# A change to a kernel

A Trainium2 kernel in raw Bass. Each change is traced through the code before it is run; then its result is given, and at the end why.

## The inputs

The reference program's inputs, by name, type and shape:

~~~text
L0_attn_hidden_states: float32 [1, 2048, 256]
L0_attn_w_qkv: float32 [768, 256]
L0_attn_w_o: float32 [256, 256]
L0_ffn_Wg: float32 [16, 256]
L0_ffn_balance_bias: float32 [16]
L0_ffn_W1: float32 [16, 256, 128]
L0_ffn_W2: float32 [16, 128, 256]
L1_attn_W: float32 [256, 768]
L1_attn_b: float32 [768]
L1_ffn_w_router: float32 [256, 16]
L1_ffn_we1: float32 [16, 256, 128]
L1_ffn_we3: float32 [16, 256, 128]
L1_ffn_we2: float32 [16, 128, 256]
L1_ffn_ws1: float32 [256, 512]
L1_ffn_ws3: float32 [256, 512]
L1_ffn_ws2: float32 [512, 256]
~~~

## The kernel

This version passes the check below. Parts that the changes do not touch are left out, as marked.

~~~python
from contextlib import ExitStack
import concourse.bass as bass
from concourse import mybir
ALU = mybir.AluOpType
ACT = mybir.ActivationFunctionType
F32 = mybir.dt.float32
BF16 = mybir.dt.bfloat16
I32 = mybir.dt.int32
U32 = mybir.dt.uint32
AX_X = mybir.AxisListType.X
P = 128
S = 2048
D = 256
T = S // P
KH = D // P
CH = 512
C = S // CH
TC = CH // P
NH = 16
HD = D // NH
HG = 4
NG = NH // HG
# ... lines 23 to 25 left out
TOP0, TOP1 = 2, 4
# ... lines 27 to 29 left out
XW = D + 2
# ... lines 31 to 38 left out
Q_PART = [0, 0, 0, 1, 1, 2]
K_PART = [0, 1, 2, 0, 1, 0]
TERMS = len(Q_PART)
# ... lines 42 to 44 left out
class Steps:
    def __init__(self, eng, sem):
        self.eng, self.sem, self.n = eng, sem, 0
# ... lines 48 to 50 left out
    def sync(self):
        self.eng.wait_ge(self.sem, self.n)
    def then(self, instruction):
        self(instruction)
        self.sync()
# ... lines 56 to 58 left out
    def sb(self, name, shape, dt=F32):
        return self.ctx.enter_context(self.nc.sbuf_tensor(name, shape, dt))
    def ps(self, name, shape, dt=F32):
        return self.ctx.enter_context(self.nc.psum_tensor(name, shape, dt))
    def sem(self, name):
        return self.ctx.enter_context(self.nc.semaphore(name))
# ... lines 65 to 101 left out
def route(dve, step, r, scores, top, tiles, eps, factor, masks_ready, ranks_ready, ranks, slots_ready, ranks_read=None, ended_free=None):
# ... lines 103 to 124 left out
    step(dve.scalar_tensor_tensor(r["weight"][:, :, 0:top], best[:, :, 0:top], factor,
                                  r["sum"][:, :].unsqueeze(2).to_broadcast([P, T, top]), ALU.mult, ALU.mult))
# ... lines 127 to 129 left out
    count, before, total, rank = r["count"], r["before"], r["total"], r["ps_rank"]
# ... lines 131 to 162 left out
    for k in range(top):
# ... lines 164 to 166 left out
        step.then(dve.tensor_reduce(r["slotf"][:, k, :], r["any"][:, :, :], AX_X, ALU.add))
        dve.tensor_copy(r["slot"][:, k, :], r["slotf"][:, k, :]).then_inc(slots_ready, 1)
# ... lines 169 to 179 left out
def route_ranks(pe, r, masks_ready):
    pe.wait_ge(masks_ready, 1)
    flat = r["any16"][:, :, :].rearrange("p i e -> p (i e)")
# ... lines 183 to 189 left out
        mm = pe.matmul(r["ps_counts"][c], r["ones16"][:, :], r["hots_flat"][c][:, k, :], start=(k == 0), stop=(k == TOP1 - 1))
    return mm
def chunk_best(dve, step, r, c, logits, masks_ready):
# ... lines 193 to 200 left out
    dve.tensor_tensor(r["hots"][c], r["argf"][:, cs, 0:TOP1].rearrange("p i k -> p k i").unsqueeze(3).to_broadcast(
        [P, TOP1, TC, E]), r["iota_e"].unsqueeze(1).to_broadcast([P, TOP1, TC, E]), ALU.is_equal).then_inc(masks_ready, 1)
def chunk_slots(dve, step, r, c, ranks_ready, slots_ready):
# ... lines 204 to 216 left out
    step.then(dve.tensor_reduce(r["slotf"][:, :, cs], r["placed"], AX_X, ALU.add))
    dve.tensor_copy(r["slot"][:, :, cs], r["slotf"][:, :, cs]).then_inc(slots_ready, 1)
def choice_margins(dve, r, margins_ready):
    best = r["best"]
    dve.tensor_tensor(r["weight"][:, :, :], best[:, :, 0:TOP1], best[:, :, 0:1].to_broadcast([P, T, TOP1]),
                      ALU.subtract).then_inc(margins_ready, 1)
# ... lines 223 to 226 left out
    step(dve.scalar_tensor_tensor(r["weight"][:, :, :], r["weight"][:, :, :], factor,
                                  r["sum"][:, :].unsqueeze(2).to_broadcast([P, T, TOP1]), ALU.mult, ALU.mult))
def region_ends(dve, r, pads_ready):
    dve.tensor_copy(r["pad_row"][:, :], r["start"][0:1, C - 1, :, TC]).then_inc(pads_ready, 1)
def tile_tables(dve, step, r, tiles):
    total, ended, tilef = r["total"][0:1, :], r["ended"][:, 0:tiles, :], r["tilef"][:, 0:tiles]
    step.then(dve.scalar_tensor_tensor(total, r["start"][0:1, C - 1, :, TC], float(P - 1), r["given"][0:1, 0, :, 0],
# ... lines 234 to 238 left out
    step(dve.tensor_scalar(total, total, -float(P), float(CAP), ALU.mult, ALU.add))
# ... lines 240 to 244 left out
    step.then(dve.tensor_scalar(tilef, tilef, float(E - 1), None, ALU.min))
# ... lines 246 to 249 left out
    step.then(dve.tensor_reduce(tilef, ended, AX_X, ALU.add))
    step.then(dve.scalar_tensor_tensor(tilef, r["iota_t"][0:1, 0:tiles], float(P), tilef, ALU.mult, ALU.add))
# ... lines 252 to 259 stand in the diff
    for t in range(TERMS):
        src = m.qk_parts[Q_PART[t], g * HG * HD:(g + 1) * HG * HD, c * CH:(c + 1) * CH]
        eng.dma_start(m.qs[c][t * HD:(t + 1) * HD, :, :], src.rearrange("(h d) t -> d h t", d=HD)).then_inc(done, 16)
def parts_written(eng, m, n):
    eng.wait_ge(m.parts_out[n % len(m.parts_out)], 16 * (n // len(m.parts_out) + 1))
def load_first_group(eng, m, c):
    for n in range(4 * c, 4 * c + 4):
        parts_written(eng, m, n)
    load_keys(eng, m, 0, slice(c * CH, (c + 1) * CH), m.first_in[c])
    load_queries(eng, m, 0, c, m.first_in[c])
# ... lines 270 to 272 left out
def clear(eng, m, buf, first, last, done):
    width = buf.shape[1]
    for at in range(first, last, CLEAR):
        n = min(CLEAR, last - at)
        eng.dma_start(buf.rearrange("(j p) d -> p j d", p=P)[:, at:at + n, :],
                      m.zeros[:, 0:width].unsqueeze(1).to_broadcast([P, n, width])).then_inc(done, 16)
def common(nc, m):
    m.x = m.sb("x_res", [P, T, D])
    m.ident = m.sb("ident", [P, P])
# ... lines 282 to 293 left out
    masks = m.sb("masks", [P, TOP1 + 1, T, E])
    m.r = {
        "best": m.sb("best", [P, T, 8]), "arg": m.sb("arg", [P, T, 8], U32), "argf": m.sb("argf", [P, T, 8]),
        "hot": masks[:, 0:TOP1, :, :], "any": masks[:, TOP1, :, :], "any16": m.sb("any16", [P, T, E], BF16),
        "sum": m.sb("top_sum", [P, T]), "weight": m.sb("weight", [P, T, TOP1]),
        "count": m.sb("count", [P, E, T]), "before": m.sb("before", [P, E, T]), "total": m.sb("total", [P, E]),
        "total_i": m.sb("total_i", [P, E], I32), "end": m.sb("end", [P, E]),
        "slotf": m.sb("slotf", [P, TOP1, T]), "slot": m.sb("slot", [P, TOP1, T], U32),
        "ended": masks[0:1, :, :, :].rearrange("p k i e -> p (k i e)")[:, 0:NT1 * E].rearrange("p (t e) -> p t e", e=E),
        "tilef": m.sb("tilef", [1, NT1]), "tile_e": m.sb("tile_e", [1, EPAD + NT1 + 3 * EPAD], I32),
        "iota_e": m.iota_f[:, 0:E].unsqueeze(1), "iota_t": m.iota_f, "ones_e": m.ones_f[:, 0:E],
# ... lines 305 to 311 stand in the diff
    m.xd0 = m.scratch("xd0", [NT0 * P, D])
    m.xd1 = m.scratch("xd1", [E * CAP + P, XW])
    m.yd0 = m.scratch("yd0", [NT0 * P, D])
    m.yd1 = m.scratch("yd1", [YRING * P + S * TOP1, D])
    m.qk_parts = m.scratch("qk_parts", [PARTS, 2 * D, S], BF16)
# ... lines 317 to 343 left out
    for n, pair in enumerate(pairs):
# ... lines 345 to 365 left out
def attention_plan():
# ... lines 367 to 380 left out
    at = {"exp": 0, "pv": 0, "row": 0, "moe": 0, "turn": 0, "out": 0, "sum": 0, "values": False}
# ... lines 382 to 387 left out
    def run_pe(cost, after, values=False):
# ... lines 389 to 392 left out
    def bank():
# ... lines 394 to 413 left out
    def before_moe():
        if at["moe"] == len(moe) or at["exp"] < moe[at["moe"]][0]:
            return None
        _, name, j = moe[at["moe"]]
# ... lines 418 to 476 left out
    def place_moe(after):
        _, name, j = moe[at["moe"]]
# ... lines 479 to 507 left out
    before = {"exp": before_exp, "pv": before_pv, "row": before_row, "moe": before_moe}
# ... lines 509 to 514 left out
    while True:
        while at["sum"] < len(closing) and at["moe"] == len(moe) and at["exp"] >= closing[at["sum"]][0]:
# ... lines 517 to 519 left out
        late = at["exp"] < len(exps) and upto[at["row"]] < pace[at["exp"]] - LAG
        alone = at["row"] == len(rows) and at["moe"] == len(moe)
        rank = {"exp": 1 if alone else 3 if busy[0] else 0, "pv": 2 if at["exp"] - 2 * at["pv"] < PV_LAG + 1 else 0.2,
# ... lines 523 to 531 left out
        _, kind, after = min(choices, key=lambda choice: choice[0])
        place[kind](after)
# ... lines 534 to 539 stand in the diff
MOMENTS_AT = (306, 313)
BEFORE_LAST = len(PROJECT_AT)
def with_shares(plan):
    exps = [u for u in plan if u[0] == "exp"]
    due, at, n = [], 0, 0
    for u in plan:
        if u[0] == "exp":
            at += 1
        elif u[0] == "pv":
            g, c, k, _ = exps[2 * u[1]][1:]
            if g % 2 and k == TC * (c + 1) - 1 and n + 1 < len(SHARES):
                assert SHARES[n] == (g // 2, c)
# ... lines 552 to 554 left out
    due += [(at, "project", i) for i, at in enumerate(PROJECT_AT)] + [(at, "moments", c) for c, at in enumerate(MOMENTS_AT)]
    due.sort(key=lambda step: step[0])
    out, at = [], 0
# ... lines 558 to 564 left out
SHARES = [(k, c) for k in range(2) for c in range(C)]
NOT_ROWS = ("exp", "pv", "sum", "fetch", "moments", *(name for name, _ in SHARE_STEPS))
def divisors_out(eng, m, g, c):
    k, half = g // 2, g % 2
    eng.wait_ge(m.o_copied, g * C + c + 1)
    for h in range(HG):
        eng.dma_start(m.den[k * C + c, (half * HG + h) * CH:(half * HG + h + 1) * CH].unsqueeze(0),
                      m.o_now[32 * h + HD:32 * h + HD + 1, :]).then_inc(m.o_moved, 16)
def heads_home(eng, m, g, c):
    k, half, cs = g // 2, g % 2, slice(c * CH, (c + 1) * CH)
    eng.wait_ge(m.o_copied, g * C + c + 1)
    for h in range(HG):
        home = (half * HG + h) * HD
        eng.dma_start(m.o_t[home:home + HD, 2 * k, cs], m.o_now[32 * h:32 * h + HD, :]).then_inc(m.o_moved, 16)
MOVES, SPREADS = 16 * 2 * HG, 16 * NH // 2
def gather_divisors(eng, m, n):
    k, c = SHARES[n]
    eng.wait_ge(m.o_moved, MOVES * ((2 * k + 1) * C + c + 1))
    eng.dma_start(m.divisor, m.den[n, :].rearrange("(p j) -> p j", p=P)).then_inc(m.o_hops, 16)
def return_divisors(eng, m, n):
    eng.wait_ge(m.inverted, n + 1)
    eng.dma_start(m.rec[n, :].rearrange("(p j) -> p j", p=P), m.divisor).then_inc(m.o_hops, 16)
def spread_divisors(eng, m, n):
    k, c = SHARES[n]
    eng.wait_ge(m.o_hops, 32 * n + 32)
# ... lines 590 to 592 left out
def invert_divisors(dve, m, n):
    dve.wait_ge(m.o_hops, 32 * n + 16)
    dve.reciprocal(m.divisor, m.divisor).then_inc(m.inverted, 1)
def share_heads(dve, m, n):
    k, c = SHARES[n]
    cs = slice(c * CH, (c + 1) * CH)
    dve.wait_ge(m.o_spread, SPREADS * (n + 1))
    dve.tensor_tensor(m.o_t[:, 2 * k, cs], m.o_t[:, 2 * k, cs], m.o_t[:, 2 * k + 1, cs], ALU.mult).then_inc(m.shared, 1)
def stage_first(nc, m, a):
# ... lines 602 to 608 left out
    with ExitStack() as ctx:
# ... lines 610 to 625 left out
        yg = l.sb("moe0_yg", [P, 2, TOP0, D])
        ps_st = [l.ps(f"ps_st{b}", [P, 2, CH]) for b in range(2)]
        NSM = ROW_BANKS
        ps_row = [l.ps(f"ps_row{b}", [P, CH]) for b in range(NSM)]
        ps_o = l.ps("ps_o", [P, CH])
# ... lines 631 to 636 left out
        xn, stat = m.xn, m.stat
# ... lines 638 to 651 left out
        xn_ready, t_done, xt_ready = l.sem("a_xn_ready"), l.sem("a_t_done"), l.sem("a_xt_ready")
# ... lines 653 to 658 left out
        k_in = [l.sem(f"b_k_in{b}") for b in range(2)]
        q_in = [l.sem(f"b_q_in{c}") for c in range(C)]
        rows_in = [l.sem(f"b_rows_in{b}") for b in range(2)]
        st_done, exp_done, pv_done = l.sem("b_st_done"), l.sem("b_exp_done"), l.sem("b_pv_done")
# ... lines 663 to 674 left out
        def last_pv(g, c):
            return (max(n for n, u in enumerate(exps) if u[1:3] == (g, c)) + 1) // 2
        def ends_pair(m):
            return exps[2 * m][3] == TC * (exps[2 * m][2] + 1) - 1
# ... lines 679 to 685 left out
        def rows_out(eng, n, c):
            eng.wait_ge(parts_ready, n + 1)
            for part in range(PARTS):
                eng.dma_start(qs[c][KROWS + part:KROWS + part + 1, :, :].rearrange("r h t -> r (h t)"),
                              max_parts[n % 2][:, part, :]).then_inc(rows_in[n % 2], 16)
        @block.sync
        def _(sp):
# ... lines 693 to 698 left out
            for n in range(4 * C):
                c, o = n // 4, n % 4
                sp.wait_ge(low_ready, n + 1)
                sp.dma_start(m.qk_parts[:, o * P:(o + 1) * P, c * CH:(c + 1) * CH].rearrange("r p t -> p r t"),
# ... lines 703 to 719 stand in the diff
                        load_queries(sp, m, g + 1, c, q_in[c])
                    if (g, c) != (NG - 1, C - 1):
                        divisors_out(sp, m, g, c)
                        heads_home(sp, m, g, c)
                elif u[0] == "gather":
                    if u[1] == 0:
                        sp.wait_ge(slots_ready, TOP0 + 1)
                        for k in range(KH):
                            sp.dma_start(m.wo[k], a["w_o_t"][k * P:(k + 1) * P, :]).then_inc(m.wo_in, 16)
                    gather_divisors(sp, m, u[1])
                elif u[0] == "return":
# ... lines 731 to 745 stand in the diff
                sp.wait_ge(rows_in[b], 16 * MDMA * len(turns) // 2)
        @block.gpsimd
        def _(pool):
# ... lines 749 to 751 left out
            step(pool.memset(m.ident[:, :], 0.0))
            step.sync()
            pool.memset(m.ones_f[:, :], 1.0).then_inc(zero_ready, 1)
            step(pool.affine_select(out=m.ident[:, :], in_=m.ident[:, :], compare_op=ALU.not_equal, fill=1.0,
# ... lines 756 to 784 left out
            def place_weights(j):
                if j == 0:
                    pool.wait_ge(m.moe0_w_in, 32)
                    pool.wait_ge(slots_ready, TOP0 + 1)
# ... lines 789 to 795 left out
                pool.tensor_copy(w1_now[:, :, :], m.w1[:, :, bass.ds(experts.pop(j), 1), :]).then_inc(w1_placed, 1)
            at = 0
            for u in plan:
                if u[0] == "exp":
                    _, g, c, k, _ = u
# ... lines 801 to 803 left out
                    if 0 <= sent < len(rows_to_send):
# ... lines 805 to 808 left out
                        pool.indirect_dma_start(
                            out=m.xd0, out_offset=bass.IndirectOffsetOnAxis(m.r["slot"][:, choice, i:i + 1], 0),
                            in_=m.xn[:, i, :], in_offset=None).then_inc(dispatched, 16)
                    if sent == len(rows_to_send):
                        pool.wait_ge(dispatched, 16 * TOP0 * T)
# ... lines 814 to 840 left out
                elif u[0] == "fetch":
# ... lines 842 to 845 left out
                    if i >= 2:
                        pool.wait_ge(summed, (i - 1) * TOP0)
# ... lines 848 to 852 left out
        def _(act):
            def copy_output(at):
                g, c = exps[at][1:3]
                act.wait_ge(pv_done, (at + 1) // 2)
                if (g, c) != (0, 0):
                    act.wait_ge(m.o_moved, MOVES * (g * C + c))
                act.copy(m.o_now, ps_o[:, :]).then_inc(m.o_copied, 1)
# ... lines 860 to 868 left out
            def turned_tokens(c):
                for i in range(c * TC, (c + 1) * TC):
                    act.wait_ge(t_done, i + 1)
                    act.copy(xt[:, :, i * P:(i + 1) * P], ps_t[i % 2]).then_inc(xt_ready, 1)
            def values_and_gate(c):
                for i in range(c * TC, (c + 1) * TC):
                    act.wait_ge(v_done, i + 1)
                    act.copy(m.v_all[:, i, :, 0:HD], ps_v[i % 2][:, 0:D].rearrange("p (h d) -> p h d", d=HD))
                    act.copy(scores[:, i, :], ps_v[i % 2][:, D:D + E]).then_inc(v_copied, 1)
# ... lines 878 to 881 left out
            def high(n):
# ... lines 883 to 885 left out
                act.copy(split[:, n % PB, 0, :], ps_qk[n % 2]).then_inc(high_ready, 1)
            def mid(n):
                act.wait_ge(rest_ready, n + 1)
                act.copy(split[:, n % PB, 1, :], rest[:, n % 2, :]).then_inc(mid_ready, 1)
# ... lines 890 to 924 left out
            for u in plan:
                if u[0] == "exp":
# ... lines 927 to 935 left out
                    if at >= NPB:
                        act.wait_ge(pv_done, (at - NPB) // 2 + 1)
# ... lines 938 to 942 left out
                elif u[0] == "h":
# ... lines 944 to 947 left out
                    bank = ps_row[row_of["h", j] % NSM]
                    act.activation(h_tanh[:, j % 2, :], bank[:, 0:P], ACT.Tanh, scale=0.5)
                    act.copy(h_copy[:, j % 2, :], bank[:, 0:P]).then_inc(h_used, 1)
        @block.vector
        def _(dve):
# ... lines 953 to 960 left out
            def first_norm(c):
                norm_apply(dve, step, m.x, xn, stat, c, std_wanted, std_ready)
                dve.sem_inc(xn_ready, 1)
# ... lines 964 to 1016 left out
            for u in plan:
# ... lines 1018 to 1041 left out
                if u[0] == "sum":
                    i = u[1]
                    dve.wait_ge(gathered[i % 2], 16 * TOP0 * (i // 2 + 1))
                    for k in range(TOP0):
                        dve.scalar_tensor_tensor(m.x[:, i, :], yg[:, i % 2, k, :], m.r["weight"][:, i, k:k + 1],
                                                 m.x[:, i, :], ALU.mult, ALU.add).then_inc(summed, 1)
                        dve.wait_ge(summed, i * TOP0 + k + 1)
# ... lines 1049 to 1057 left out
                bank = ps_row[n % NSM]
                if u[0] == "project":
                    i = u[1]
                    dve.wait_ge(summed, (i + 1) * TOP0)
                    dve.tensor_tensor(m.x[:, i, :], bank[:, 0:D], m.x[:, i, :], ALU.add).then_inc(row_used, 1)
                elif u[0] == "x":
                    dve.tensor_copy(xs_t[:, u[1] % 2, :, :],
                                    bank[:, 0:D].rearrange("p (k t) -> p k t", k=KH)).then_inc(row_used, 1)
                elif u[0] == "y":
# ... lines 1067 to 1069 left out
                    dve.tensor_copy(ys[:, j % XB, :], bank[:, 0:D]).then_inc(row_used, 1)
                elif u[0] == "max":
                    g, c, pieces = u[1:]
# ... lines 1073 to 1099 left out
        def _(pe):
# ... lines 1101 to 1103 left out
            def parts_there(g, c):
# ... lines 1105 to 1107 left out
                if g == 0:
                    pe.wait_ge(m.first_in[c], 16 * 2 * TERMS)
                    return
                pe.wait_ge(q_in[c], 16 * TERMS * g)
                if c == 0:
                    pe.wait_ge(k_in[g % 2], 16 * TERMS * ((g + 1) // 2))
            def values():
                at = state["pv"]
                _, g, c, k, _ = exps[at]
# ... lines 1117 to 1130 left out
                mm.then_inc(pv_done, 1)
# ... lines 1132 to 1140 left out
            def turn_tokens(c):
                pe.wait_ge(xn_ready, c + 1)
                for i in range(c * TC, (c + 1) * TC):
                    if i >= 2:
                        pe.wait_ge(xt_ready, i - 1)
# ... lines 1146 to 1148 left out
            def project_values(c):
                for i in range(c * TC, (c + 1) * TC):
                    pe.wait_ge(xt_ready, i + 1)
# ... lines 1152 to 1179 left out
            for u in plan:
                if u[0] == "exp":
                    g, c, k, pair = u[1:]
# ... lines 1183 to 1208 left out
                bank = ps_row[n % NSM]
                if u[0] == "max":
                    g, c, pieces = u[1:]
# ... lines 1212 to 1264 left out
def rolled(eng, lag, tiles, unroll, tick, ahead=lambda j: None):
# ... lines 1266 to 1279 left out
def shared_tail(pe, m, bank, i):
    cols = bank[:, i % 2 * D:(i % 2 + 1) * D]
    for s in range(HS // P):
        pe.matmul(cols, m.hid_s[:, s, i * P:(i + 1) * P], m.ws2[:, s, :], start=(s == 0), stop=False)
    for k in range(KH):
        mm = pe.matmul(cols, m.xt2[:, k, i * P:(i + 1) * P], m.wq[:, k, :], start=False, stop=(k == KH - 1))
    return mm
def stage_experts(nc, m, out):
    tiles, top, xd, yd = NT1, TOP1, m.xd1, m.yd1
# ... lines 1289 to 1291 left out
    with ExitStack() as ctx:
# ... lines 1293 to 1302 left out
        yg8 = l.sb("moe1_yg", [P, T // 2, top, D])
        spare = w1[:, :, :, :].rearrange("p k e h -> p (k e h)")
        spare4 = spare[:, 0:T // 4 * top * D].rearrange("p (i k d) -> p i k d", k=top, d=D)
        last4 = w2[:, :, :].rearrange("p e d -> p (e d)").rearrange("p (i k d) -> p i k d", k=top, d=D)
        yg = [yg8[:, i, :, :] for i in range(T // 2)] + [spare4[:, i, :, :] for i in range(T // 4)] + [
# ... lines 1308 to 1312 left out
        ps_tail = [b[:, :] for b in (*bank_x, *bank_h, *bank_g, *bank_y)]
        x_in = m.x_in
        y_out = [l.sem(f"moe1_y_out{b}") for b in range(U)]
        fetched, stored = m.fetched, m.stored
        pool_sem, home_ready = l.sem("moe1_pool"), l.sem("moe1_home_ready")
        x_turned, x_copied = l.sem("moe1_x_turned"), l.sem("moe1_x_copied")
        h_done, act_done, hid_ready = l.sem("moe1_h_done"), l.sem("moe1_act_done"), l.sem("moe1_hid_ready")
        w_placed = l.sem("moe1_w_placed")
        y_done, y_copied = l.sem("moe1_y_done"), l.sem("moe1_y_copied")
        tail_done, finished = l.sem("moe1_tail_done"), l.sem("moe1_finished")
        scaled = l.sem("moe1_scaled")
        yg_pair = [yg8[:, 2 * n:2 * n + 2, :, :] for n in range(T // 4)] + [
            spare4[:, 2 * n:2 * n + 2, :, :] for n in range(T // 8)] + [last4[:, 2 * n:2 * n + 2, :, :] for n in range(T // 8)]
        step_sem = l.sem("moe1_dve")
        block = ctx.enter_context(nc.Block())
        def rows_of(i):
            return yd[(U + i * top) * P:(U + (i + 1) * top) * P, :].rearrange("(p k) d -> p (k d)", k=top).rearrange(
                "p (k d) -> p k d", k=top)
# ... lines 1331 to 1338 left out
        def place(copy, engine, j, u, k):
            return copy(w_now[:, u % 2, k, :], w1[:, k, bass.ds(expert_of(j, engine), 1), :])
        @block.sync
        def _(sp):
# ... lines 1343 to 1351 left out
                    sp.dma_start(xs[:, u % U, :], xd[bass.ds(first_rows[u], P), :]).then_inc(x_in[u % U], 16)
            rolled(sp, 0, tiles, BODY, tick, load_rows)
            for b in range(U):
                sp.wait_ge(y_out[b], 16 * len(range(b, tiles, U)))
            for n in range(T // 2):
                sp.dma_start(yg[2 * n], rows_of(2 * n)).then_inc(fetched[n], 16)
            for n in range(T // 2):
                sp.wait_ge(finished, n + 1)
                sp.dma_start(out[0, 2 * n * P:2 * (n + 1) * P, :].rearrange("(i p) d -> p i d", p=P),
                             m.x[:, 2 * n:2 * n + 2, :]).then_inc(stored, 16)
            sp.wait_ge(stored, 16 * T // 2)
        @block.scalar
        def _(act):
            def tick(j, u):
                if there(j):
# ... lines 1367 to 1369 left out
                    place(act.copy, mybir.EngineType.Activation, j, u, 1)
                    act.wait_ge(x_turned, j + 1)
                    act.copy(xs_t[:, b, :, :], ps_x[b][:, :, :]).then_inc(x_copied, 1)
# ... lines 1373 to 1379 left out
            act.wait_ge(m.moe1_w_in, W_PIECES * 16)
            rolled(act, 1, tiles, BODY, tick)
            for b in range(U):
                act.wait_ge(y_out[b], 16 * len(range(b, tiles, U)))
            for n in range(T // 2):
                act.dma_start(yg[2 * n + 1], rows_of(2 * n + 1)).then_inc(fetched[n], 16)
            for n in range(T // 2):
                act.wait_ge(fetched[n], 32)
                for k in range(top):
                    for i in (2 * n, 2 * n + 1):
                        mul = act.activation(yg[i][:, k, :], yg[i][:, k, :], ACT.Copy, scale=m.r["weight"][:, i, k:k + 1])
                    mul.then_inc(scaled, 1)
        @block.vector
        def _(dve):
# ... lines 1394 to 1411 left out
                    dve.tensor_copy(ys[:, to, :], ps_y[b][:, :]).then_inc(y_copied, 1)
            dve.wait_ge(m.moe1_w_in, W_PIECES * 16)
            rolled(dve, 2, tiles, BODY, tick)
            step = Steps(dve, step_sem)
            for n in range(T // 2):
                both = m.x[:, 2 * n:2 * n + 2, :]
                for k in range(top):
                    dve.wait_ge(scaled, n * top + k + 1)
                    step.then(dve.tensor_tensor(both, yg_pair[n][:, :, k, :], both, ALU.add))
                if 2 * n < TAIL_FIRST:
                    dve.sem_inc(finished, 1)
                else:
                    dve.wait_ge(tail_done, n + 1 - TAIL_FIRST // 2)
                    dve.scalar_tensor_tensor(both, ps_tail[n].rearrange("p (i d) -> p i d", d=D), 1.0 / (TOP1 + 1), both,
                                             ALU.mult, ALU.add).then_inc(finished, 1)
        @block.gpsimd
        def _(pool):
            step = Steps(pool, pool_sem)
            step.then(pool.iota(ring_i[:, :], [[P, U]], base=0, channel_multiplier=1))
            step.then(pool.tensor_copy(ring[:, :], ring_i[:, :]))
            for j in range(tiles + 3):
# ... lines 1433 to 1443 left out
        def _(pe):
            pe.wait_ge(m.moe1_w_in, W_PIECES * 16)
            def tick(j, u):
                if there(j):
                    b = u % 2
                    pe.wait_ge(x_in[u % U], (j - u % U) * (16 // U) + 16)
                    for k in range(KH):
                        mm = pe.transpose(ps_x[b][:, k, :], xs[:, u % U, k * P:(k + 1) * P], m.ident[:, :])
# ... lines 1452 to 1468 left out
                              start=True, stop=True).then_inc(y_done, 1)
            rolled(pe, 2, tiles, BODY, tick)
            pe.wait_ge(x_copied, tiles)
            pe.wait_ge(hid_ready, tiles)
            for n in range(TAIL_FIRST // 2, T // 2):
                if n == T // 2 - 2:
                    pe.wait_ge(y_copied, tiles)
                for i in (2 * n, 2 * n + 1):
                    mm = shared_tail(pe, m, ps_tail[n], i)
                mm.then_inc(tail_done, 1)
TAIL_FIRST, TAIL_BEFORE = 6, 14
ROOT_BEFORE = 7
def stage_second(nc, m, a):
    with ExitStack() as ctx:
        l = Memory(nc, ctx)
        DP = D + 1
        xn = l.sb("xn2", [P, T, XW])
        home = l.sb("home", [P, TOP1, T], I32)
# ... lines 1487 to 1494 left out
        gram = l.sb("gram", [P, KH, DP])
# ... lines 1496 to 1502 left out
        gate = l.sb("gate", [P, 2, CH])
        xt, hid, wq = m.xt2, m.hid_s, m.wq
        ps_t = [l.ps(f"ps_t2{b}", [P, CH]) for b in range(2)]
        banks_g = [l.ps(f"ps_gram{b}", [P, CH]) for b in range(KH)]
        ps_g = [b[:, 0:DP] for b in banks_g]
        bank_l = l.ps("ps_l2", [P, CH])
        ps_ab = [l.ps(f"ps_ab{b}", [P, CH]) for b in range(2)]
        ps_o = l.ps("ps_o2", [P, 2, D])
        ps_tail = [banks_g[1], banks_g[0], bank_l]
        ps_gw, ps_sums, ps_ones = banks_g, bank_l, banks_g[0]
        ps_w = [ps_o[:, 0, :], ps_ab[0][:, 0:D]]
        W = TC * E
        routed = [bank_l[:, 0:3 * W], ps_ab[1][:, 0:3 * W], bank_l[:, 3 * W:6 * W], ps_ab[0][:, 0:3 * W]]
# ... lines 1516 to 1520 left out
        flat = m.r["hot"].rearrange("p k i e -> p (k i e)").bitcast(BF16)
        hots = [flat[:, c * TOP1 * W:(c + 1) * TOP1 * W] for c in range(C)]
        r["hots"] = [h.rearrange("p (k i e) -> p k i e", k=TOP1, e=E) for h in hots]
        r["hots_flat"] = [h.rearrange("p (k w) -> p k w", k=TOP1) for h in hots]
        r["placed"] = m.r["any"].rearrange("p i e -> p (i e)").rearrange("p (k i e) -> p k i e", k=TOP1, e=E)
# ... lines 1526 to 1530 left out
        tail_done = l.sem("e_tail_done")
# ... lines 1532 to 1534 left out
        xn_ready, t_done, xt_ready, l_done = l.sem("e_xn_ready"), l.sem("e_t_done"), l.sem("e_xt_ready"), l.sem("e_l_done")
# ... lines 1536 to 1538 left out
        gram_done, gram_copied = l.sem("e_gram_done"), l.sem("e_gram_copied")
        gw_done, prod_ready, norms_done = l.sem("e_gw_done"), l.sem("e_prod_ready"), l.sem("e_norms_done")
# ... lines 1541 to 1546 left out
        units = [(c, s) for c in range(C) for s in range(HS // P)]
        @block.sync
# ... lines 1549 to 1554 stand in the diff
            return_divisors(sp, m, last)
            spread_divisors(sp, m, last)
# ... lines 1557 to 1576 left out
            for half in range(2):
                sp.wait_ge(dispatched[half], 16 * TOP1 * T // 2)
# ... lines 1579 to 1581 left out
        def _(pool):
            step = Steps(pool, pool_sem)
            pool.memset(xn[:, :, D:DP], 1.0).then_inc(ones_ready, 1)
            step.then(pool.iota(home[:, :, :], [[1, TOP1], [TOP1 * P, T]], base=YRING * P, channel_multiplier=TOP1))
            for c in range(C):
                pool.wait_ge(slots_ready, c + 1)
                for k in range(TOP1):
                    for half in range(2):
                        i = c * TC + 2 * half
                        if k:
                            pool.wait_ge(dispatched[half], 32 * (c * TOP1 + k))
                        step.then(pool.tensor_copy(xn[:, i:i + 2, DP:XW], home[:, k, i:i + 2].unsqueeze(2)))
                        for i in (i, i + 1):
                            pool.indirect_dma_start(out=m.xd1, in_=xn[:, i, :], in_offset=None,
                                                    out_offset=bass.IndirectOffsetOnAxis(r["slot"][:, k, i:i + 1], 0)
                                                    ).then_inc(dispatched[half], 16)
            for half in range(2):
                pool.wait_ge(dispatched[half], 16 * TOP1 * T // 2)
        @block.scalar
        def _(act):
# ... lines 1602 to 1605 left out
            def copy_turned(i):
                act.wait_ge(t_done, i + 1)
                act.copy(xt[:, :, i * P:(i + 1) * P],
                         ps_t[i % 2][:, 0:D].rearrange("p (k t) -> p k t", k=KH)).then_inc(xt_ready, 1)
# ... lines 1610 to 1616 stand in the diff
                normalize(c * TC)
                for i in range(c * TC, (c + 1) * TC - 1):
                    normalize(i + 1)
                    copy_turned(i)
                copy_turned((c + 1) * TC - 1)
            act.wait_ge(gram_done, 1)
            for k in range(KH):
                act.copy(gram[:, k, :], ps_g[k]).then_inc(gram_copied, 1)
            act.wait_ge(logit_ready, 1)
            act.activation(r["weight"][:, :, :], r["weight"][:, :, :], ACT.Exp).then_inc(exp_ready, 1)
            for n in range(len(units)):
                if n == ROOT_BEFORE:
                    act.wait_ge(square_ready, 1)
# ... lines 1630 to 1635 left out
        def _(dve):
# ... lines 1637 to 1643 left out
            def variances(c):
                cs = slice(c * TC, (c + 1) * TC)
# ... lines 1646 to 1674 left out
            last = len(SHARES) - 1
            step(dve.tensor_copy(inside[:, :, :], m.within[:, :].rearrange("p (e i) -> p e i", i=T)[:, :, 0:TC + 1]))
            step(dve.memset(m.tile_row[:, :], 0))
            step(dve.tensor_scalar(given[:, 0, :, 0], m.iota_f[:, 0:E], float(CAP), None, ALU.mult))
            dve.sem_inc(added, BEFORE_LAST)
            dve.sem_inc(bn_ready, BEFORE_LAST)
            dve.sem_inc(mv_ready, BEFORE_LAST)
            dve.sem_inc(std_wanted, BEFORE_LAST // TC)
            scales(0)
            tile(8)
            scales(1)
            tile(9)
# ... lines 1687 to 1695 stand in the diff
            best_of(1)
            tile(14)
# ... lines 1698 to 1713 left out
            def sums_of():
                dve.wait_ge(gram_copied, KH)
                for k in range(KH):
                    dve.tensor_copy(sums[:, k, :], gram[:, k, D:DP].to_broadcast([P, P])).then_inc(gram_copied, 1)
            def products():
                dve.wait_ge(b_in, 16)
                for k in range(KH):
                    dve.wait_ge(gw_done, k + 1)
                    step(dve.tensor_tensor(prod[:, k, 0:2 * D], ps_gw[k][:, :], w[:, k, 0:2 * D], ALU.mult))
                    step(dve.tensor_tensor(prod[:, k, 2 * D:3 * D], ps_gw[k][:, D:2 * D], w[:, k, 2 * D:3 * D], ALU.mult))
                step.sync()
                dve.sem_inc(prod_ready, 1)
            bqk, bk, bv = bias[:, 0:2 * D], bias[:, D:2 * D], bias[:, 2 * D:3 * D]
            def squares():
                dve.wait_ge(norms_done, 1)
                step.then(dve.tensor_scalar(t1[:, :], bqk, float(S), None, ALU.mult))
# ... lines 1730 to 1732 left out
            def key_values():
                step.then(dve.scalar_tensor_tensor(kv[:, :], bv, float(S), ps_o[:, 1, :], ALU.mult, ALU.add))
# ... lines 1735 to 1737 left out
                step.then(dve.tensor_tensor(kv[:, :], ps_o[:, 0, :], kv[:, :], ALU.add))
# ... lines 1739 to 1751 left out
            def weighted():
# ... lines 1753 to 1755 left out
                dve.sem_inc(wq_ready, 1)
# ... lines 1757 to 1788 left out
            moved(12, 16)
            for b, bank in enumerate(ps_tail):
                dve.wait_ge(tail_done, b + 1)
                pair = m.x[:, 2 * b:2 * b + 2, :]
                step(dve.scalar_tensor_tensor(pair, bank[:, :].rearrange("p (i d) -> p i d", d=D), 1.0 / (TOP1 + 1), pair,
                                              ALU.mult, ALU.add))
            gated(14)
            gated(15)
            step.sync()
        @block.tensor
        def _(pe):
            def turn(tiles):
                for i in tiles:
                    pe.wait_ge(xn_ready, i + 1)
                    if i >= 2:
                        pe.wait_ge(xt_ready, i - 1)
                    for k in range(KH):
                        mm = pe.transpose(ps_t[i % 2][:, k * P:(k + 1) * P], xn[:, i, k * P:(k + 1) * P], m.ident[:, :])
                    mm.then_inc(t_done, 1)
            def score(tiles):
                for i in tiles:
                    pe.wait_ge(xt_ready, i + 1)
                    for k in range(KH):
                        mm = pe.matmul(ps_l[i // TC][:, i % TC, :], xt[:, k, i * P:(i + 1) * P], wr[:, k, :],
                                       start=(k == 0), stop=(k == KH - 1))
                    mm.then_inc(l_done, 1)
            def ranks(c):
                chunk_ranks(pe, r, c, masks_ready).then_inc(ranks_ready, 1)
            def add_gram(tiles):
                for i in tiles:
                    for k in range(KH):
                        mm = pe.matmul(ps_g[k], xn[:, i, k * P:(k + 1) * P], xn[:, i, 0:DP],
                                       start=(i == 0), stop=(i == T - 1))
                return mm
            def project(tiles):
                for i in tiles:
# ... lines 1825 to 1833 left out
            project(range(10, 11))
# ... lines 1835 to 1842 stand in the diff
            turn(range(6, 8))
            project(range(11, 12))
            score(range(4, 8))
# ... lines 1846 to 1855 left out
            score(range(8, 12))
# ... lines 1857 to 1862 left out
            score(range(12, 16))
            add_gram(range(12, 16)).then_inc(gram_done, 1)
            ranks(3)
            pe.wait_ge(s_in, 32)
            def shared(n):
# ... lines 1868 to 1878 left out
                                   start=(k == 0), stop=(k == KH - 1))
                mm.then_inc(b_done, 1)
            shared(0)
            pe.wait_ge(gram_copied, KH)
            for k in range(KH):
                for j in range(KH):
                    mm = pe.matmul(ps_gw[k][:, :], gram[:, j, k * P:(k + 1) * P], w[:, j, 0:2 * D],
                                   start=(j == 0), stop=(j == KH - 1))
                mm.then_inc(gw_done, 1)
# ... lines 1888 to 1890 left out
            pe.wait_ge(gram_copied, 2 * KH)
            for k in range(KH):
                pe.matmul(ps_sums[:, :], sums[:, k, :], w[:, k, 0:2 * D], start=(k == 0), stop=(k == KH - 1))
            for k in range(KH):
                pe.matmul(ps_o[:, 1, :], sums[:, k, :], w[:, k, 2 * D:3 * D], start=(k == 0), stop=(k == KH - 1))
# ... lines 1896 to 1899 left out
            for k in range(KH):
                mm = pe.matmul(ps_o[:, 0, :], m.ones_f[:, :], prod[:, k, 2 * D:3 * D],
                               start=(k == 0), stop=(k == KH - 1))
            mm.then_inc(norms_done, 1)
            for n in range(4, TAIL_BEFORE):
# ... lines 1905 to 1907 left out
            pe.wait_ge(hid_ready, HS // P * -(-TAIL_FIRST // TC))
            for b, bank in enumerate(ps_tail):
                for i in (2 * b, 2 * b + 1):
                    mm = shared_tail(pe, m, bank, i)
                mm.then_inc(tail_done, 1)
            for n in range(TAIL_BEFORE, len(units)):
                shared(n)
def two_layers(nc, a, out):
    with ExitStack() as ctx:
# ... lines 1917 to 1919 left out
        m.fetched, m.stored = [m.sem(f"moe1_fetched{n}") for n in range(T // 2)], m.sem("stored")
        m.o_t = m.sb("o_t", [P, NG, S])
        m.o_moved, m.o_hops, m.o_spread, m.o_copied = m.sem("o_moved"), m.sem("o_hops"), m.sem("o_spread"), m.sem("o_copied")
        m.inverted, m.shared, m.wo_in = m.sem("o_inverted"), m.sem("o_shared"), m.sem("o_wo_in")
# ... lines 1924 to 1977 left out
~~~

## The check

Each version is built for the chip and then run in the instruction-level simulator with its race detector on. The run must end, and the outputs must be finite and agree with the reference within bounds. A version can fail by a data race, a semaphore race, a deadlock, NaN or inf, wrong values, a read of memory that it has not written, or a refusal by the build. The simulator fills memory that was never written with NaN and refuses most reads of bytes that still belong to an earlier tile.

## Change 1, to the kernel above

~~~diff
--- before.py
+++ after.py
@@ -252,8 +252,8 @@
     step.then(dve.tensor_scalar(tilef, tilef, float(E * CAP), None, ALU.min))
     dve.tensor_copy(r["tile_row"][:, 0:tiles], tilef).then_inc(r["tables_ready"], 1)
 PB = 4
-def load_keys(eng, m, g, tokens, done):
-    for t in range(TERMS):
+def load_keys(eng, m, g, tokens, done, terms=range(TERMS)):
+    for t in terms:
         src = m.qk_parts[K_PART[t], D + g * HG * HD:D + (g + 1) * HG * HD, tokens]
         eng.dma_start(m.ks[g % 2][t * HD:(t + 1) * HD, :, tokens], src.rearrange("(h d) t -> d h t", d=HD)).then_inc(done, 16)
 def load_queries(eng, m, g, c, done):
@@ -305,7 +305,8 @@
         "within": m.within, "before16": m.before16, "ones16": m.ones16,
     }
     flat = masks[:, TOP0:TOP1, :, :].rearrange("p k i e -> p (k i e)")
-    m.o_now, m.divisor = flat[:, 0:CH], m.r["slotf"][:, TOP0:TOP1, :].rearrange("p k i -> p (k i)")
+    m.o_now, divisor = flat[:, 0:CH], m.sb("divisor", [P, NH // 2 * CH // P])
+    m.divisor = divisor[:, :]
     m.wo = [m.r[name].rearrange("p e i -> p (e i)") for name in ("count", "before")]
     m.den = m.scratch("den", [2 * C, NH // 2 * CH])
     m.rec = m.scratch("rec", [2 * C, NH // 2 * CH])
@@ -534,6 +535,7 @@
     while at["sum"] < len(closing):
         add_sum()
     return plan
+KEY_SPACE = 3
 SHARE_STEPS = (("gather", 3), ("invert", 13), ("return", 14), ("spread", 17), ("share", 28))
 SHARES_AT = {0: 290, 4: 291, 1: 293, 5: 294, 2: 306, 3: 308, 6: 312}
 PROJECT_AT = (297, 299, 301, 303, 305, 307, 309, 311)
@@ -703,17 +705,18 @@
                              split[:, n % PB, :, :]).then_inc(m.parts_out[n % len(m.parts_out)], 16)
                 if c > 0 and o == 1:
                     load_first_group(sp, m, c - 1)
-            def keys_of(g):
-                if g >= 2:
-                    sp.wait_ge(pv_done, last_pv(g - 2, C - 1))
-                load_keys(sp, m, g, slice(0, S), k_in[g % 2])
             load_first_group(sp, m, C - 1)
             sp.wait_ge(qk_done, 4 * C)
             sp.dma_start(ks[1][KROWS:MROWS, :, :].rearrange("r h (j t) -> r (h j) t", t=P),
                          m.ones16[0:PARTS, :].unsqueeze(1).to_broadcast([PARTS, HG * T, P])).then_inc(ones_in[1], 16)
-            n = 0
+            n, at, pieces = 0, 0, []
             for u in plan:
-                if u[0] == "pv" and ends_pair(u[1]):
+                if u[0] == "exp":
+                    at += 1
+                    while pieces and pieces[0][0] <= at:
+                        _, g, t = pieces.pop(0)
+                        load_keys(sp, m, g, slice(0, S), k_in[g % 2], [t])
+                elif u[0] == "pv" and ends_pair(u[1]):
                     g, c = exps[2 * u[1]][1:3]
                     if g + 1 < NG:
                         sp.wait_ge(pv_done, u[1] + 1)
@@ -731,15 +734,16 @@
                     return_divisors(sp, m, u[1])
                 elif u[0] == "spread":
                     spread_divisors(sp, m, u[1])
-                    if SHARES[u[1]] == (0, 1):
-                        keys_of(2)
                 elif u[0] == "turn":
                     g, c = u[1:3]
                     if n:
                         rows_out(sp, n, c)
                     n += 1
-                    if (g, c) in ((0, 1), (2, 2)):
-                        keys_of(g + 1)
+                    if (g, c) == (0, 1):
+                        load_keys(sp, m, 1, slice(0, S), k_in[1])
+                    if g + 1 < NG and g >= 1 and c == 2:
+                        sp.wait_ge(pv_done, last_pv(g - 1, C - 1))
+                        pieces += [(at + KEY_SPACE * t, g + 1, t) for t in range(TERMS)]
                     if (g, c) == (1, 0):
                         clear(sp, m, m.xd1, E * CAP // P, E * CAP // P + 1, m.cleared[1])
             for b in range(2):
@@ -1549,6 +1553,7 @@
         def _(sp):
             last = len(SHARES) - 1
             divisors_out(sp, m, NG - 1, C - 1)
+            heads_home(sp, m, NG - 1, C - 1)
             sp.dma_start(wr[:, :, :], a["w_router"].rearrange("(k p) e -> p k e", p=P)).then_inc(w_in, 16)
             gather_divisors(sp, m, last)
             sp.dma_start(w[:, :, :], a["w_attn"].rearrange("(k p) o -> p k o", p=P)).then_inc(w_in, 16)
@@ -1610,7 +1615,6 @@
             def normalize(i):
                 act.activation(xn[:, i, 0:D], m.x[:, i, :], ACT.Identity, bias=shift[:, i:i + 1],
                                scale=stat["std"][:, i:i + 1]).then_inc(xn_ready, 1)
-            heads_home(act, m, NG - 1, C - 1)
             for c in range(C):
                 root_of(c)
                 act.wait_ge(shift_ready, c + 1)
@@ -1687,9 +1691,9 @@
             tile(10)
             invert_divisors(dve, m, last)
             best_of(0)
-            share_heads(dve, m, last)
             slots_of(0)
             tile(11)
+            share_heads(dve, m, last)
             tile(12)
             scales(2)
             tile(13)
@@ -1835,8 +1839,8 @@
             turn(range(2, 4))
             pe.wait_ge(w_in, 32)
             pe.wait_ge(ones_ready, 1)
+            score(range(0, 4))
             add_gram(range(0, 2))
-            score(range(0, 4))
             turn(range(4, 6))
             ranks(0)
             add_gram(range(2, 3))
~~~

### Trace

1. The diff in order, without judgement.
 - `load_keys` takes `terms` and loops over it; it touches `m.ks[g % 2]` and `done`.
 - `m.divisor` moves from `slotf[:, TOP0:TOP1, :]` to a new SBUF tensor `divisor`.
 - `KEY_SPACE = 3` is added.
 - `keys_of` goes; `at` and `pieces` appear in the sync loop, touching `ks` and `k_in`.
 - `keys_of(2)` leaves the spread branch; the turn branch loads group 1 at (0, 1) and queues groups 2 and 3 at turns (1, 2) and (2, 2).
 - `heads_home` for the last chunk moves from scalar to sync in stage two, touching `o_t` and `o_moved`.
 - DVE runs `slots_of(0)` and `tile(11)` before `share_heads(last)`.
 - PE runs `score(range(0, 4))` before `add_gram(range(0, 2))`.

2. `load_keys` counts. The default still issues TERMS = 6 DMAs of 16, so `load_first_group` gives `first_in[c]` 96 from keys and 96 from queries, which meets `16 * 2 * TERMS` = 192. Six pieces of one term each add 96 to `k_in[g % 2]`. PE waits `16 * TERMS * ((g + 1) // 2)`: 96 on `k_in[1]` for g=1, 96 on `k_in[0]` for g=2, 192 on `k_in[1]` for g=3. All agree. The Trainium skill warns that two DMAs sharing one semaphore can meet a partial wait; here each wait is for the whole sum issued, and group 3's pieces are issued only after the group 1 values are done, so no later increment can stand in.

3. Is a key buffer overwritten while PE reads it? For g=1 at turn (1, 2), SP runs `wait_ge(pv_done, last_pv(0, 3))` before queuing, and pieces write `ks[0]` rows t*16 to t*16+16. The last pv of group 0 follows its score matmuls on PE, whose matmuls complete in order. The wait is once per group, and all six pieces come later on SP. For g=2 the wait is `last_pv(1, 3)` and the buffer is `ks[1]`. At g=1 of the early branch (0, 1), `ks[1]` has no earlier group. Reads of `qk_parts` follow `parts_written` for all 16 n. Closed by `sp.wait_ge(pv_done, last_pv(g - 1, C - 1))`.

4. Are all pieces issued? At a turn with counter `at`, entries are at, at+3, ..., at+15. The next exp raises the counter and pops t=0; t=5 goes out at counter at+15. Causal chunks have 4, 8, 12 and 16 key tiles, with two head pairs: 8+16+24+32 = 80 exps a group. Group 1's c=2 starts at exp 104, so turn (1, 2) is at or before that, and t=5 is out by about 119 of 160. Group 2's c=2 starts at 184, so its last piece is out by about 199 of 240. None is left over, and the `elif` chain keeps the other unit kinds.

5. Can the SP wait deadlock? Suspicion: turn (1, 2) may stand in the plan before the last pv of (0, 3), and SP then holds back something that pv needs. ACT's output copy for (0, 3) needs `o_moved` of (0, 2), from `divisors_out` and `heads_home`. The queries for (1, 2) are loaded in the same pv branch that ends (0, 2), and the maxima for (1, 2) need them, so that branch precedes turn (1, 2) on SP. `rows_out` for that turn is issued before the new wait. Turn (0, 3)'s rows are earlier still. So the remaining pvs of group 0 need nothing behind the wait.

6. The other direction: max (2, 0) on PE waits `k_in[0]` >= 96, while SP may sit on a pv or turn unit before popping t=5. Between turn (1, 2) and max (2, 0) stand most of the maxima of (1, 3), the longest chunk. The earlier placement came with spread of share (0, 1), after (1, 1) ended at exp 104, apparently plus 17; the new last piece falls at about that point or sooner. For group 3 the loads now end 15 exps later than at turn (2, 2), with most of the maxima of (2, 3) between. The plan's exact pacing is in lines left out, so this closes on spacing rather than on a printed count.

7. `divisor`: `NH // 2 * CH // P` = 8*512/128 = 32 columns, the shape of the old view and of `"(p j) -> p j"` of 4096 values. Cost is 128 bytes a partition; the space sum cannot be formed. It is written by the gather DMA before `reciprocal`, which waits `32 * n + 16`, and read by return after `inverted`. No read precedes a write.

8. Why it matters: `chunk_slots` writes `slotf[:, :, 0:4]` for all k, which now happens before `share_heads` waits for `o_spread`, while the return DMA may still read the divisors. With the old alias that would collide; with the new tensor no byte is common.

9. `heads_home` on SP. It waits `o_copied` >= 16 and issues 4 DMAs; with `divisors_out` that is 128, so `o_moved` reaches 128*16 = 2048. `gather_divisors(7)` waits 128*((2*1+1)*4+3+1) = 2048, and both movers are ahead of it on SP, so no self-wait. ACT loses these 4 DMAs and a wait on its own copy. `o_now` lies in masks[:, 2:4]. With E taken as 16, the `hots` fill 1024 bf16 = 512 fp32 words, masks 0 and 1; `placed` is mask 4. No overlap, and DVE has `o_hops` 240, which follows the moves.

10. DVE order: tile(10), invert, best_of(0), slots_of(0), tile(11), share_heads, tile(12). Does `slots_of(0)` wait on PE work that needs `shared`? PE runs turn(2..3), score(0..3), add_gram, turn(4..5), ranks(0), add_gram, turn(6..7), project(11). Ranks(0) needs `masks_ready` from best_of(0), which needs those scores. Turn(4..7) needs `xn_ready` up to 8, from scales(1), already run. Project(11) reads chunk 2 of `o_t`, while share 7 writes chunk 3 (tiles 12 to 15). So nothing before tile(12) needs `share_heads(last)`, and tile(12) still follows it.

11. PE order: scores go to `bank_l`, gram to `banks_g`, different banks, so `start` in one does not clear the other's bits. `w_in` 32 and `ones_ready` precede both. The next printed writer of `bank_l` is ranks(0), after `masks_ready`; score(8..11) into `bank_l` stays later than `slots_of(0)`, whose place only moved earlier.

12. Weighing: no fault is established. The riskiest new access is the pieces' write into `ks`, ordered by the `pv_done` wait; the residual risk is a plan where max (3, 0) comes before the last piece. The earlier slot work is made safe by the separate `divisor`. The forecast is that the version passes.

Verdict before the run: it passes the check (chance of passing: 80 in 100).

### Result

The version passed the check. It also gave the right result on a Trainium2 chip.

## Why change 1 passed

A near version failed with a data race:

~~~text
RaceCondition: Single-core race (core 0)
WRITE(slotf) without proper synchronization with prior op READ(slotf) that updates o_hops to 256, but this WRITE only waited on o_hops >= 240. The prior op is SDMA packets on HWDGE queue of SP (qSPDynamicHW) engines 0,1,2,3,4,5,6,7,8,9,10,11,12,13,14,15 (#409 on engine 0).
Prior Instruction I-10547 :  SP DMACopy wait:S[o_inverted]>=8 out=[dt.float32@rec_set+28672:[[32, 128], [1, 32]]] in=[dt.float32@slotf_set+32:[[64, 128], [1, 32]]] queue=qSPDynamicHW mode=Copy oob_is_err=True cce_op=AluOpType.bypass single_packet=False ant_dge_precooked=True  update:S[o_hops]+=16
[cut]
~~~

From that version to this one (the hunks that bear on the fault; 11 others are left out):

~~~diff
--- before.py
+++ after.py
@@ -306,5 +306,6 @@
     }
     flat = masks[:, TOP0:TOP1, :, :].rearrange("p k i e -> p (k i e)")
-    m.o_now, m.divisor = flat[:, 0:CH], m.r["slotf"][:, TOP0:TOP1, :].rearrange("p k i -> p (k i)")
+    m.o_now, divisor = flat[:, 0:CH], m.sb("divisor", [P, NH // 2 * CH // P])
+    m.divisor = divisor[:, :]
     m.wo = [m.r[name].rearrange("p e i -> p (e i)") for name in ("count", "before")]
     m.den = m.scratch("den", [2 * C, NH // 2 * CH])
~~~

The likeliest break is DVE's new order: `slots_of(0)` now runs before `share_heads(dve, m, last)`. `share_heads` waits `SPREADS * (n + 1)` on `o_spread`, and `spread_divisors` on SP first waits `32 * n + 32` on `o_hops`. That chain used to put the return DMA's read of the divisors before DVE's later writes. With `slots_of(0)` moved ahead, DVE has only waited in `invert_divisors` for `32 * n + 16`, which is 240 for n = 7, while the return DMA raises `o_hops` to 256.

What keeps it right is `divisor = ... m.sb("divisor", [P, NH // 2 * CH // P])`. The divisors no longer lie in `slotf[:, TOP0:TOP1, :]`, so `chunk_slots`, which reduces into `r["slotf"][:, :, cs]`, shares no byte with them.

The near version kept the alias, and its message names exactly this: `WRITE(slotf)` waited on `o_hops >= 240`, against SP's DMACopy that reads `slotf_set+32` with steps `[[64, 128], [1, 32]]`. That is columns 32 to 63 of a 64-column row, the k = 2 and 3 part. The rule comes from the message and the code: before a compute write over a DMA's source, the writing engine must know that DMA complete, or the write must use other bytes.

The trace in hindsight. The forecast was right. Step 8 decided it: it named the return DMA's read against the early `slotf` write and closed it with the separate tensor. Step 9 takes E as 16, which is not printed, but its result does not need the value: the `hots` fill C * TOP1 * TC * E = 64 * E bf16, or 32 * E words, which is masks 0 and 1 for any E. It passes over who else touches those masks. Step 6 closes on spacing because the plan's pacing is in left-out lines, and step 4's exp counts rest on the same unseen plan. Step 10 depends on the order inside `best_of` and `slots_of`, partly unprinted. The pass settles the doubt about key pieces arriving before `max (3, 0)`, for this plan, and the possible SP deadlock at the new `pv_done` wait.

To carry over. When an instruction is moved ahead of a wait, list the buffers that this wait protected, aliases included, and check that each later write on that engine still follows the DMA reads of those bytes or no longer shares them.
